# A change to a kernel

A Trainium2 kernel in raw Bass. Each change is traced through the code before it is run; then its result is given, and at the end why.

## The inputs

From the reference program:

~~~python
kernel_name = 'mk_pixart_seq_d4_seqx_r4_d05e4d'
~~~

The reference program's inputs, by name, type and shape:

~~~text
x: float32 [2, 1024, 256]
ctx_1024: float32 [2, 64, 256]
cond_1024: float32 [2, 256]
L0_xcond_Wq: float32 [256, 256]
L0_xcond_bq: float32 [256]
L0_xcond_Wkv: float32 [256, 512]
L0_xcond_bkv: float32 [512]
L0_xcond_Wp: float32 [256, 256]
L0_xcond_bp: float32 [256]
L0_xcond_Wss_q: float32 [256, 512]
L0_xcond_bss_q: float32 [512]
L0_xcond_Wss_kv: float32 [256, 512]
L0_xcond_bss_kv: float32 [512]
L1_xcond_ln_gamma: float32 [256]
L1_xcond_ln_beta: float32 [256]
L1_xcond_Wq: float32 [256, 256]
L1_xcond_Wk: float32 [256, 256]
L1_xcond_Wv: float32 [256, 256]
L1_xcond_router_W: float32 [768, 3]
L1_xcond_router_b: float32 [3]
L1_xcond_e_w1: float32 [3, 768, 512]
L1_xcond_e_b1: float32 [3, 512]
L1_xcond_e_w2: float32 [3, 512, 256]
L1_xcond_e_b2: float32 [3, 256]
L1_xcond_gate_w1: float32 [768, 256]
L1_xcond_gate_b1: float32 [256]
L1_xcond_gate_w2: float32 [256, 256]
L1_xcond_gate_b2: float32 [256]
L1_xcond_out_w: float32 [256, 256]
L1_xcond_out_b: float32 [256]
L2_xcond_W_mod: float32 [256, 1536]
L2_xcond_b_mod: float32 [1536]
L2_xcond_W_qkv: float32 [256, 768]
L2_xcond_b_qkv: float32 [768]
L2_xcond_W_proj: float32 [256, 256]
L2_xcond_b_proj: float32 [256]
L2_xcond_W_qc: float32 [256, 256]
L2_xcond_b_qc: float32 [256]
L2_xcond_W_kvc: float32 [256, 512]
L2_xcond_b_kvc: float32 [512]
L2_xcond_W_cproj: float32 [256, 256]
L2_xcond_b_cproj: float32 [256]
L2_xcond_W_mlp1: float32 [256, 1024]
L2_xcond_b_mlp1: float32 [1024]
L2_xcond_W_mlp2: float32 [1024, 256]
L2_xcond_b_mlp2: float32 [256]
L3_xcond_w_ada: float32 [256, 2304]
L3_xcond_b_ada: float32 [2304]
L3_xcond_w_qkv: float32 [256, 768]
L3_xcond_b_qkv: float32 [768]
L3_xcond_w_so: float32 [256, 256]
L3_xcond_b_so: float32 [256]
L3_xcond_w_q: float32 [256, 256]
L3_xcond_b_q: float32 [256]
L3_xcond_w_kv: float32 [256, 512]
L3_xcond_b_kv: float32 [512]
L3_xcond_w_co: float32 [256, 256]
L3_xcond_b_co: float32 [256]
L3_xcond_w_m1: float32 [256, 2048]
L3_xcond_b_m1: float32 [2048]
L3_xcond_w_m2: float32 [1024, 256]
L3_xcond_b_m2: float32 [256]
~~~

## The kernel

This version passes the check below. Parts that the changes do not touch are left out, as marked.

~~~python
from contextlib import ExitStack
import numpy as np
import concourse.bass as bass
import concourse.mybir as mybir
F32 = mybir.dt.float32
F32R = mybir.dt.float32r
ALU = mybir.AluOpType
ACT = mybir.ActivationFunctionType
X = mybir.AxisListType.X
P = 128
D = 256
KC = D // P
B = 2
# ... lines 14 to 21 left out
S = 64
SHIFT = 64
E = 3
RH = 512
MC = E * RH // P
# ... lines 27 to 37 left out
N_MOD = 38
# ... lines 39 to 41 left out
M_HB = 48
N_MC = 62
# ... lines 44 to 46 left out
C_COND = 118
N_COL = 122
# ... lines 49 to 57 left out
def build(nc, out, g):
    es = ExitStack()
    with es:
        base = (nc.sbuf_base + 63) // 64 * 64
        top = [base]
        def at(name, shape, dt, offset):
            return nc.alloc_sbuf_tensor_at(name, shape, dt, offset=offset)
        def keep(name, shape, dt=F32):
# ... lines 66 to 73 left out
        def sem(name):
            return es.enter_context(nc.semaphore(name))
        ident = keep("ident", [P, P])
# ... lines 77 to 82 left out
        sel3 = keep("sel3", [E, E, P])
        b2 = keep("b2", [E, D])
        vb2 = keep("vb2", [P, D])
        vb3 = keep("vb3", [P, D])
        rb = keep("rb", [P, E])
        colT = keep("colT", [P, N_COL])
        mod2 = keep("mod2", [P, B, N_MC])
        kT2 = keep("kT2", [P, 3, KC, B, S])
        v_ctx2 = keep("v_ctx2", [P, B, 3, HC, 32])
        kw2 = keep("kw2", [P, KC, B, S])
        N_VW = E * RH + D + E
        vw2 = keep("vw2", [S, B, N_VW])
        rc2 = keep("rc2", [P, B, E])
        mod = keep("mod", [P, N_MC])
# ... lines 97 to 99 left out
        rc = keep("rc", [P, E])
        x = keep("x", [P, T, D])
        s_sel = at("s_sel", [P, 4, 4, P], F32, top[0])
# ... lines 103 to 112 left out
        lg = keep("lg", [P, NB, TB, E])
        rm = keep("rm", [P, NB, TB])
        RA = region(40 * 1024 + 64)
        RC1 = region(34 * 1024)
        RC2 = region(24 * 1024)
        RF = region(48 * 1024)
        assert top[0] <= nc.sbuf_usable_end, (top[0], nc.sbuf_usable_end)
        K1 = 1024
        def weights(start, items):
            made, o = [], start
            for name, shape in items:
                made.append(at(name, shape, F32, o))
                o += (int(np.prod(shape[1:])) * 4 + 31) // 32 * 32
            return made, o
        (wq0, wp0, w1, wg1, wr, w2, wg2, wout, wv2, wqk2), e0 = weights(RA, [
            ("wq0", [P, KC, D]), ("wp0", [P, KC, D]), ("w1", [P, E, KC, RH]), ("wg1", [P, KC, D]),
            ("wr", [P, KC, E]), ("w2", [P, MC, D]), ("wg2", [P, KC, D]), ("wout", [P, KC, D]),
            ("wv2", [P, KC, D]), ("wqk2", [P, KC, 2 * D])])
        assert e0 <= RC1
        (wproj, wqc, wcp, wm1, wm2, wqkv3, wso, wq3, wco), e1 = weights(RC1, [
            ("wproj", [P, KC, D]), ("wqc", [P, KC, D]), ("wcp", [P, KC, D]), ("wm1", [P, KC, HID]),
            ("wm2", [P, NC_HID, D]), ("wqkv3", [P, KC, 3 * D]), ("wso", [P, KC, D]), ("wq3", [P, KC, D]),
            ("wco", [P, KC, D])])
# ... lines 136 to 152 stand in the diff
        oT = at("oT", [P, NB, KC, BLK], F32, RF + 8 * K1)
        ring = at("ring", [P, 4, BLK], F32, RF + 16 * K1)
        kblk = at("kblk", [P, KC, HC, S], F32, RF + 16 * K1)
        rs = at("rs", [P, BLK], F32, RF + 20 * K1)
        m8 = at("m8", [P, 2, H, TOPK], F32, RF + 22 * K1)
        prob = at("prob", [P, 2, 1024], F32, RF + 24 * K1)
        probT = at("probT", [P, 2, HC, P], F32, RF + 32 * K1)
        vx = at("vx", [P, HC, 64], F32, RF + 40 * K1)
        o_tok = at("o_tok", [P, 2, D], F32, RF + 42 * K1)
        wprobT = at("wprobT", [P, 2, HC, P], F32, RF + 32 * K1)
        wkblk = at("wkblk", [P, 2, HC, P], F32, RF + 40 * K1)
        vw = at("vw", [S, N_VW], F32, RC2)
        p1T = at("p1T", [S, NB, BLK], F32, RC2 + 8 * K1)
        gT = at("gT", [P, NB, KC, BLK], F32, RC2 + 12 * K1)
        g1 = [at("g1_0", [P, KC, BLK], F32, RC2 + 20 * K1), at("g1_1", [P, KC, BLK], F32, RF + 44 * K1)]
        p1 = at("p1", [P, NB, TB, S], F32, RF + 24 * K1)
        pT = at("pT", [E, NB, BLK], F32, RF + 26 * K1)
        p_bc = at("p_bc", [P, NB, E, BLK], F32, RF + 32 * K1)
        rT = [at("rT_0", [P, KC, BLK], F32, RF + 44 * K1), at("rT_1", [P, KC, BLK], F32, RC2 + 20 * K1)]
        qx = at("qx", [P, 4, L], F32R, RA)
        kx = at("kx", [P, 4, L], F32R, RA + 16 * K1)
        dense = [at(n, [P, L], F32R, o) for n, o in (("q_hi", RC2 + 8 * K1), ("q_lo", RA + 32 * K1),
                                                     ("k_hi", RC2), ("k_lo", RC2 + 4 * K1))]
        v2 = at("v2", [P, T, H * VS + HD], F32, RC2 + 12 * K1)
        pt = at("pt", [P, 8, L], F32, RF + 16 * K1)
        accS = at("accS", [P, 2, BLK], F32, RF + 8 * K1)
        mt = at("mt", [P, T, P], F32, RF + 12 * K1)
        gate3 = [at("gate3_0", [P, 4, BLK], F32, RA), at("gate3_1", [P, 4, BLK], F32, RF + 16 * K1)]
        up3 = [at("up3_0", [P, 4, BLK], F32, RA + 8 * K1), at("up3_1", [P, 4, BLK], F32, RF + 24 * K1)]
        taken = at("taken", [P, 2, H * S], F32, RA + 16 * K1)
        prob3 = at("prob3", [P, 3, H * S], F32, RA + 24 * K1)
# ... lines 184 to 194 stand in the diff
        ln_turned, hT_ready = sem("ln_turned"), sem("hT_ready")
        q_done, qT_ready = sem("q_done"), sem("qT_ready")
        kblk_ready, s_ready, s_read, p_exp, p_turned, pT_ready = (sem(n) for n in (
            "kblk_ready", "s_ready", "s_read", "p_exp", "p_turned", "pT_ready"))
        ts_ready, ts_read, top_marked, top_sub, top_exp, top_ready, tp_turned, tpT_ready, tpv_done, to_ready, to_turned, toT_ready = (sem(n) for n in (
            "ts_ready", "ts_read", "top_marked", "top_sub", "top_exp", "top_ready", "tp_turned", "tpT_ready", "tpv_done", "to_ready", "to_turned", "toT_ready"))
        pv_done, o_ready, o_turned, oT_ready = sem("pv_done"), sem("o_ready"), sem("o_turned"), sem("oT_ready")
        y_done, yT_ready, y_turned, x_final = sem("y_done"), sem("yT_ready"), sem("y_turned"), sem("x_final")
        p1s_done, p1_sub, p1_exp, p1_ready, p1_turned, p1T_ready = (sem(n) for n in (
            "p1s_done", "p1_sub", "p1_exp", "p1_ready", "p1_turned", "p1T_ready"))
        lg_done, lg_sub, lg_exp, lg_ready, lg_turned, pT_made = (sem(n) for n in (
            "lg_done", "lg_sub", "lg_exp", "lg_ready", "lg_turned", "pT_made"))
        g1_done, g1_ready, g2_done, gT_ready, pbc_done, pbc_ready = (sem(n) for n in (
            "g1_done", "g1_ready", "g2_done", "gT_ready", "pbc_done", "pbc_ready"))
        mt_clear, ot_turned, passed = sem("mt_clear"), sem("ot_turned"), sem("passed")
        h1_done, h1_act, h1_ready, w2_done, rT_ready = (sem(n) for n in (
            "h1_done", "h1_act", "h1_ready", "w2_done", "rT_ready"))
        h2_done, h2_ready, w22_done = sem("h2_done"), sem("h2_ready"), sem("w22_done")
        h3_done, h3_read, h3_ready, w32_done = sem("h3_done"), sem("h3_read"), sem("h3_ready"), sem("w32_done")
        v_done, v_ready, v2_clear = sem("v_done"), sem("v_ready"), sem("v2_clear")
        ring_ready, ring_read, spread_read, hi_ready = (sem(n) for n in ("ring_ready", "ring_read", "spread_read", "hi_ready"))
        st_ready, pt_ready, pv2_done, acc_read, mt_ready = (sem(n) for n in (
            "st_ready", "pt_ready", "pv2_done", "acc_read", "mt_ready"))
        qk3_done, qk3_ready, v3_done, v3_ready, v3_clear = (sem(n) for n in (
            "qk3_done", "qk3_ready", "v3_done", "v3_ready", "v3_clear"))
        wk_ready, ws_ready, ws_read, wp_exp, wp_turned, wpT_ready, wpv_done, wo_ready = (sem(n) for n in (
            "wk_ready", "ws_ready", "ws_read", "wp_exp", "wp_turned", "wpT_ready", "wpv_done", "wo_ready"))
# ... lines 222 to 238 stand in the diff
                n = a.shape[0] // P
                if name in ("L0_xcond_bkv", "L2_xcond_b_kvc", "L3_xcond_b_kv"):
# ... lines 241 to 249 stand in the diff
            sp.dma_start(s_sel[:, :, :, :], g["c_sel"]).then_inc(consts_ld, 16)
            sp.dma_start(k_aug[:, :], g["c_k_aug"]).then_inc(consts_ld, 16)
            sp.dma_start(sel3[:, :, :], g["c_sel3"]).then_inc(consts_ld, 16)
            for tile, name, a, z in ((vb2, "L2_xcond_b_qkv", 2 * D, 3 * D), (vb3, "L3_xcond_b_qkv", 2 * D, 3 * D),
                                     (rb, "L1_xcond_router_b", 0, E)):
                sp.dma_start(tile[:, :], g[name][a:z].unsqueeze(0).broadcast_to([P, z - a])).then_inc(consts_ld, 16)
            for i, name in enumerate(("L0_xcond_bkv", "L2_xcond_b_kvc", "L3_xcond_b_kv")):
                sp.dma_start(s_vb[:, i, :], g[name][D:2 * D].unsqueeze(0).broadcast_to([P, D])).then_inc(consts_ld, 16)
            sp.dma_start(b2[:, :], g["L1_xcond_e_b2"]).then_inc(consts_ld, 16)
            def load_ra():
                for tile, name in ((wq0, "L0_xcond_Wq"), (wp0, "L0_xcond_Wp"), (wg2, "L1_xcond_gate_w2"),
                                   (wout, "L1_xcond_out_w")):
                    sp.dma_start(tile[:, :, :], rows(g[name])).then_inc(ra_ld, 16)
                sp.dma_start(wqk2[:, :, :], rows(g["L2_xcond_W_qkv"][:, 0:2 * D])).then_inc(ra_ld, 16)
                sp.dma_start(wv2[:, :, :], rows(g["L2_xcond_W_qkv"][:, 2 * D:3 * D])).then_inc(ra_ld, 16)
                for e in range(E):
                    sp.dma_start(w1[:, e, :, :], rows(g["L1_xcond_e_w1"][e, 0:D, :])).then_inc(ra_ld, 16)
                sp.dma_start(wg1[:, :, :], rows(g["L1_xcond_gate_w1"][0:D, :])).then_inc(ra_ld, 16)
                sp.dma_start(wr[:, :, :], rows(g["L1_xcond_router_W"][0:D, :])).then_inc(ra_ld, 16)
                sp.dma_start(w2[:, :, :], g["L1_xcond_e_w2"].rearrange("e (k p) n -> p (e k) n", p=P)).then_inc(ra_ld, 16)
            load_ra()
            sp.sem_inc(out_stored, 1)
            with sp.Fori(0, B) as b:
                xb = g["x"][b, :, :]
                sp.wait_ge(out_stored, b * 64 + 1)
                sp.dma_start(x[:, 0:TB, :], xb[SHIFT:SHIFT + BLK, :].rearrange("(t p) d -> p t d", p=P)).then_inc(x_ld[0], 16)
                sp.dma_start(x[:, TB:T - 1, :], xb[SHIFT + BLK:L - SHIFT, :].rearrange("(t p) d -> p t d", p=P)).then_inc(x_ld[1], 16)
                sp.dma_start(x[0:SHIFT, T - 1, :], xb[L - SHIFT:L, :]).then_inc(x_ld[1], 16)
                sp.dma_start(x[SHIFT:P, T - 1, :], xb[0:SHIFT, :]).then_inc(x_ld[1], 16)
                sp.wait_ge(ring_read, b * N_SCORE + N_SCORE)
                sp.wait_ge(pv2_done, b * T * NP + T * NP)
                sp.dma_start(w3a[:, :, :], rows(g["L3_xcond_w_m1"])).then_inc(rc2_ld, 16)
                sp.dma_start(w3b[:, :, :], rows(g["L3_xcond_w_m2"])).then_inc(rc2_ld, 16)
                sp.wait_ge(w32_done, b * NB * NC_HID + NC_HID)
                load_ra()
                ob = out[b, :, :]
                sp.wait_ge(x_final, b * NB + 1)
                sp.dma_start(ob[SHIFT:SHIFT + BLK, :].rearrange("(t p) d -> p t d", p=P), x[:, 0:TB, :]).then_inc(out_stored, 16)
                sp.wait_ge(x_final, b * NB + 2)
                sp.dma_start(ob[SHIFT + BLK:L - SHIFT, :].rearrange("(t p) d -> p t d", p=P), x[:, TB:T - 1, :]).then_inc(out_stored, 16)
                sp.dma_start(ob[L - SHIFT:L, :], x[0:SHIFT, T - 1, :]).then_inc(out_stored, 16)
                sp.dma_start(ob[0:SHIFT, :], x[SHIFT:P, T - 1, :]).then_inc(out_stored, 16)
            sp.wait_ge(out_stored, B * 64 + 1)
            sp.wait_ge(ra_ld, (B + 1) * N_RA)
        @block.tensor
        def _(pe):
            def linear(bank, w, m, src):
                for c in range(KC):
                    ins = pe.matmul(ps[:, bank, :], w[:, c, m * P:(m + 1) * P], src[:, c, :],
                                    start=c == 0, stop=c == KC - 1)
                return ins
            def turn_block(k, src, bank=None):
                bank = 4 * k if bank is None else bank
                for c in range(KC):
                    for t in range(TB):
                        ins = pe.transpose(ps[:, bank + c, t * P:(t + 1) * P], src[:, TB * k + t, c * P:(c + 1) * P], ident[:, :])
                return ins
            pe.wait_ge(consts_ld, 14 * 16)
            pe.wait_ge(rows_ld, 28 * 16)
            pe.transpose(ps[:, 0, 0:N_COL], s_rows[0:N_COL, :], ident[0:N_COL, 0:N_COL]).then_inc(set_pe, 1)
            pe.wait_ge(set_dve, 1)
            for v in range(3):
# ... lines 312 to 345 stand in the diff
                    ins = pe.matmul(ps[:, bank, slot * P:(slot + 1) * P], w[:, c, m * P:(m + 1) * P], s_ctxT[:, v, c, :, 0, :],
                                    start=c == 0, stop=c == KC - 1)
                return ins
            for m in range(KC):
                key(0, m, s_kv0, m, 0)
                key(0, KC + m, s_kvc, m, 1)
                key(1, m, s_kv3, m, 2)
                key(1, KC + m, s_k1, m, 2)
                ins = key(2, m, s_v1, m, 2)
            ins.then_inc(set_pe, 1)
            pe.wait_ge(set_dve, 4)
            for i, (bank, w) in enumerate(((3, s_kv0), (6, s_kvc), (7, s_kv3))):
                for b in range(B):
                    for c in range(KC):
                        ins = pe.matmul(ps[:, bank, b * D:(b + 1) * D], s_ctxT[:, i, c, b, :, :].rearrange("p a s -> p (a s)"),
                                        w[:, c, D:2 * D], start=c == 0, stop=c == KC - 1)
            ins.then_inc(set_pe, 1)
            pe.wait_ge(set_dve, 5)
            for i in range(KC):
                for j in range(KC):
                    ins = pe.matmul(ps[:, 0, i * P:(i + 1) * P], s_wqT[:, j, i * P:(i + 1) * P], s_k1T[:, j, :], start=j == 0, stop=j == KC - 1)
            for b in range(B):
                for c in range(KC):
                    lhsT = s_vT[:, c, b * S:(b + 1) * S]
                    st_, sp_ = c == 0, c == KC - 1
                    pe.matmul(ps[0:S, 0, D + b * 4:D + b * 4 + E], lhsT, s_rev[:, c, :], start=st_, stop=sp_)
            for b in range(B):
                for c in range(KC):
                    lhsT = s_vT[:, c, b * S:(b + 1) * S]
                    pe.matmul(ps[0:S, 1, b * D:(b + 1) * D], lhsT, s_gev[:, c, :], start=c == 0, stop=c == KC - 1)
            pe.wait_ge(set_dve, 6)
            for b in range(B):
                for e in range(E):
                    for c in range(KC):
                        lhsT = s_vT[:, c, b * S:(b + 1) * S]
# ... lines 381 to 387 stand in the diff
                    turn_block(k, xhat, bank).then_inc(ln_turned, 1)
                def query(i, k, ln_i, w):
                    pe.wait_ge(hT_ready, b * (2 * N_LN + 2) + ln_i + k + 1)
                    linear(4 * k + 2, w, 0, hT[:, k])
                    linear(4 * k + 3, w, 1, hT[:, k]).then_inc(q_done, 1)
                def residual(i, k, turn, w=None, o_wait=None, src=oT, bank=None):
# ... lines 394 to 398 left out
                    else:
                        bank = 4 * k if bank is None else bank
                        pe.wait_ge(yT_ready, b * 2 * N_RES + 2 * i + k + 1)
                        for t in range(TB):
                            for c in range(KC):
                                ins = pe.transpose(ps[:, bank + t // 2, t % 2 * D + c * P:t % 2 * D + (c + 1) * P],
                                                   yT[:, k, c, t * P:(t + 1) * P], ident[:, :])
                        ins.then_inc(y_turned, 1)
                def context_attention(i):
# ... lines 408 to 419 left out
                    def turn(t):
# ... lines 421 to 423 left out
                        for j in range(HC):
                            ins = pe.transpose(ps[:, 4 + j // 4, j % 4 * P:(j % 4 + 1) * P], prob[:, t % 2, j * P:(j + 1) * P], ident[:, :])
# ... lines 426 to 435 left out
                    def turn_outputs(t):
# ... lines 437 to 439 left out
                        for c in range(KC):
                            ins = pe.transpose(ps[:, 7, t % 2 * D + c * P:t % 2 * D + (c + 1) * P], o_tok[:, t % 2, c * P:(c + 1) * P], ident[:, :])
# ... lines 442 to 548 left out
                def take(sem, n):
# ... lines 550 to 553 left out
                    read_by[place] = sem, n
# ... lines 555 to 605 left out
                def finish(p):
                    bank = take_dve()
                    pe.wait_ge(acc_read, b * NP + p + 1)
                    for j in range(TB):
                        ins = pe.transpose(ps[:, bank, j * P:(j + 1) * P], accS[:, p % 2, j * P:(j + 1) * P], ident[:, :])
# ... lines 611 to 640 left out
                        queries_keys(1, (at_m - 11) // 2)
                        second = uses[1]
                    if u == 5 and p >= 1:
                        finish(p - 1)
                weigh_values(T * NP - 1)
                finish(NP - 1)
                assert uses == [N_RING, N_SCORE]
# ... lines 648 to 653 stand in the diff
                    residual(2, k, True)
                for k in range(NB):
                    ln(3, k)
                for k in range(NB):
                    query(1, k, 8, wqc)
                context_attention(1)
                for k in range(NB):
# ... lines 661 to 847 left out
                        up(n)
                    if n == NC_HID + 2:
                        residual(7, 0, True, bank=6)
                    if n >= NC_HID + 2:
                        down(n - 2)
                residual(7, 1, True, bank=0)
        @block.scalar
# ... lines 855 to 875 stand in the diff
                    ins = act.activation(s_crep[:, c, bb, :], colT[:, col:col + 1].broadcast_to([P, P]), ACT.Copy)
            ins.then_inc(set_act, 1)
            act.wait_ge(set_pe, 2)
            for v in (1, 2):
                for c in range(KC):
# ... lines 881 to 886 stand in the diff
                    act.activation(vw2[:, bb, e * RH:(e + 1) * RH], ps[0:S, 2 + bb * E + e, :], ACT.Copy)
                act.activation(vw2[:, bb, MC * P:MC * P + D], ps[0:S, 1, bb * D:(bb + 1) * D], ACT.Copy)
            act.wait_ge(set_dve, 7)
            for bb in range(B):
                ins = act.activation(vw2[:, bb, MC * P + D:MC * P + D + E], ps[0:S, 0, D + bb * 4:D + bb * 4 + E], ACT.Copy)
            ins.then_inc(set_act, 1)
            act.wait_ge(set_pe, 8)
            act.wait_ge(set_act, 4)
            act.wait_ge(set_dve, 7)
            for tile, name in ((wproj, "L2_xcond_W_proj"), (wqc, "L2_xcond_W_qc"), (wcp, "L2_xcond_W_cproj"),
                               (wm1, "L2_xcond_W_mlp1"), (wm2, "L2_xcond_W_mlp2"), (wqkv3, "L3_xcond_w_qkv"),
                               (wso, "L3_xcond_w_so"), (wq3, "L3_xcond_w_q"), (wco, "L3_xcond_w_co")):
                act.dma_start(tile[:, :, :], rows(g[name])).then_inc(rc1_ld, 16)
            with act.Fori(0, B) as b:
                act.wait_ge(begun, b + 1)
                def ln(i, k, cols, bank=None):
                    bank = 4 * k if bank is None else bank
                    act.wait_ge(ln_turned, b * 2 * N_LN + 2 * i + k + 1)
                    for c in range(KC):
                        if cols is None:
                            ins = act.activation(hT[:, k, c, :], ps[:, bank + c, :], ACT.Copy)
# ... lines 908 to 911 left out
                def query(i, k, col):
                    act.wait_ge(q_done, b * 2 * N_Q + 2 * i + k + 1)
                    for c in range(KC):
                        ins = affine(qT[:, k, c, :], ps[:, 4 * k + 2 + c, :], 1.0, colT[:, col + c:col + c + 1])
# ... lines 916 to 921 left out
                def context_attention(i):
# ... lines 923 to 926 left out
                    def copy(t):
# ... lines 928 to 930 left out
                        act.activation(probT[:, t % 2, :, :], ps[:, 4:6, :].rearrange("p a (j q) -> p (a j) q", q=P), ACT.Copy).then_inc(pT_ready, 1)
                    def outputs(t):
                        act.wait_ge(o_turned, u0 + t + 1)
                        act.activation(oT[:, t // TB, :, t % TB * P:(t % TB + 1) * P], ps[:, 7, t % 2 * D:(t % 2 + 1) * D].rearrange("p (c q) -> p c q", c=KC),
                                       ACT.Copy).then_inc(oT_ready, 1)
# ... lines 936 to 956 left out
                for k in range(NB):
                    act.wait_ge(p1_turned, b * NB + k + 1)
                    act.activation(p1T[:, k, :], ps[0:S, 4 * k, :], ACT.Copy).then_inc(p1T_ready, 1)
# ... lines 960 to 967 left out
                for k in range(NB):
                    act.wait_ge(lg_turned, b * NB + k + 1)
                    act.activation(pT[:, k, :], ps[0:E, 4 * k + 3, :], ACT.Copy).then_inc(pT_made, 1)
# ... lines 971 to 981 left out
                def routed(k):
                    act.wait_ge(w2_done, n0 + k * MC + MC)
# ... lines 984 to 986 left out
                for n in range(NB * MC):
# ... lines 988 to 991 left out
                    act.activation(ring[:, n % 4, :], ps[:, n % 4, :], ACT.Silu, bias=mod[:, M_HB + m:M_HB + m + 1]).then_inc(h1_act, 1)
# ... lines 993 to 1004 left out
                def high_parts(c, qk):
                    col = (C_BQ2, C_BK2)[qk] + c
                    affine(dense[2 * qk][:, :], place(), 1.0, colT[:, col:col + 1]).then_inc(hi_ready, 1)
                def spread(p, qk):
                    if qk == 0:
                        act.activation(qx[:, p % 4, :], place(), ACT.Copy).then_inc(spread_read, 1)
# ... lines 1011 to 1019 left out
                def outputs(p):
# ... lines 1021 to 1023 left out
                    act.activation(accS[:, p % 2, :], ps[:, 7, :], ACT.Copy).then_inc(acc_read, 1)
# ... lines 1025 to 1070 left out
                for n in range(NB * NC_HID):
# ... lines 1072 to 1075 left out
                    act.activation(ring[:, n % 4, :], ps[:, n % 4, :], ACT.Gelu_apprx_tanh, bias=colT[:, C_BM1 + m:C_BM1 + m + 1]).then_inc(h2_ready, 1)
# ... lines 1077 to 1092 left out
                def window_copy(u):
# ... lines 1094 to 1096 left out
                    act.activation(wprobT[:, u % 2, :, :], ps[:, 4:6, :].rearrange("p a (j q) -> p (a j) q", q=P), ACT.Copy).then_inc(wpT_ready, 1)
# ... lines 1098 to 1113 left out
                def top_copy(t):
# ... lines 1115 to 1117 left out
                    act.activation(prob3[:, t % 3, :], ps[:, 0:2, :].rearrange("p a n -> p (a n)"), ACT.Copy).then_inc(ts_read, 1)
# ... lines 1119 to 1121 left out
                def turned(t):
                    for half in range(2):
# ... lines 1124 to 1126 left out
                        act.activation(probT[:, t % 2, 4 * half:4 * half + 4, :], ps[:, 2 + half, :].rearrange("p (j q) -> p j q", q=P), ACT.Copy).then_inc(tpT_ready, 1)
                def outputs3(t):
                    act.wait_ge(to_turned, t0 + t + 1)
                    act.activation(oT[:, t // TB, :, t % TB * P:(t % TB + 1) * P], ps[:, 2, 0:D].rearrange("p (c q) -> p c q", c=KC), ACT.Copy).then_inc(toT_ready, 1)
# ... lines 1131 to 1133 left out
                def hidden(n):
# ... lines 1135 to 1141 left out
                    affine(up3[k][:, m % 4, :], ps[:, 5, :], 1.0, colT[:, col:col + 1]).then_inc(h3_read, 1)
# ... lines 1143 to 1187 left out
        @block.vector
        def _(dve):
            steps = [0]
            def link(ins):
                steps[0] += 1
                ins.then_inc(dve_step, 1)
                dve.wait_ge(dve_step, steps[0])
            dve.wait_ge(ctx_ld, 16)
            link(dve.bn_stats(s_st[:, 0:6], s_ctx[:, :]))
            link(dve.bn_aggr(s_st[:, 6:8], s_st[:, 0:6]))
            dve.tensor_scalar(s_st[:, 8:9], s_st[:, 7:8], EPS5, None, ALU.add)
            dve.tensor_scalar(s_st[:, 9:10], s_st[:, 7:8], EPS6, None, ALU.add).then_inc(ctx_var, 1)
            dve.wait_ge(ctx_rstd, 1)
            for v in range(2):
                dve.tensor_scalar(s_xh[:, v, :], s_ctx[:, :], s_st[:, 6:7], s_st[:, 10 + v:11 + v], ALU.subtract, ALU.mult)
# ... lines 1203 to 1215 stand in the diff
                o = M_BG + KC * i
                ins = dve.tensor_tensor(mod2[:, :, o:o + KC], mod2[:, :, m:m + KC],
                                        colT[:, o:o + KC].unsqueeze(1).broadcast_to([P, B, KC]), ALU.mult)
            link(ins)
            dve.wait_ge(set_pe, 2)
            for c in range(KC):
                for b in range(B):
                    for dup in range(2):
                        ins = dve.tensor_scalar(s_ctxT[:, 0, c, b, dup, :], ps[:, 1, c * P + b * S:c * P + (b + 1) * S],
# ... lines 1225 to 1234 stand in the diff
            for m in range(KC):
                for i, (bank, slot, col) in enumerate(((0, m, C_BK0), (0, KC + m, C_BKC), (1, m, C_BK3C))):
                    dve.tensor_scalar(kT2[:, i, m, :, :], ps[:, bank, slot * P:(slot + 1) * P].rearrange("p (b s) -> p b s", b=B),
                                      colT[:, col + m:col + m + 1], None, ALU.add)
                dve.tensor_copy(s_k1T[:, m, :], ps[:, 1, (KC + m) * P:(KC + m + 1) * P])
                ins = dve.tensor_copy(s_vT[:, m, :], ps[:, 2, m * P:(m + 1) * P])
            ins.then_inc(set_dve, 1)
            dve.wait_ge(set_pe, 7)
            for i, bank in enumerate((3, 6, 7)):
                for b in range(B):
                    for odd in range(2):
                        r = slice(S * odd, S * odd + S)
                        ins = dve.tensor_tensor(v_ctx2[r, b, i, :, HD * odd:HD * odd + HD],
                                                ps[r, bank, b * D:(b + 1) * D].rearrange("p (j c) -> p j c", c=2 * HD)[:, :, HD * odd:HD * odd + HD],
                                                s_vb[r, i, :].rearrange("p (j c) -> p j c", c=2 * HD)[:, :, HD * odd:HD * odd + HD], ALU.add)
            ins.then_inc(set_dve, 1)
            dve.wait_ge(set_pe, 8)
            dve.tensor_copy(kw2[:, :, :, :].rearrange("p i b s -> p i (b s)"), ps[:, 0, 0:KC * P].rearrange("p (i n) -> p i n", i=KC)).then_inc(set_dve, 1)
            dve.wait_ge(set_dve, 7)
            dve.wait_ge(set_act, 4)
            dve.wait_ge(dve_step, steps[0])
            with dve.Fori(0, B) as b:
                dve.sem_clear(dve_step)
                steps[0] = 0
                dve.tensor_copy(mod[:, :], mod2[:, b, :])
# ... lines 1260 to 1262 left out
                dve.tensor_copy(rc[:, :], rc2[:, b, :])
                dve.tensor_copy(vw[:, :], vw2[:, b, :]).then_inc(begun, 1)
                dve.wait_ge(begun, b + 1)
                def statistics(i, k):
                    for t in range(TB):
                        ins = dve.bn_stats(st[:, k, t, :], x[:, TB * k + t, :])
                    link(ins)
                    for t in range(TB):
                        ins = dve.bn_aggr(mv[:, k, t, :], st[:, k, t, :])
                    link(ins)
                    dve.tensor_scalar(ve[:, k, :], mv[:, k, :, 1], EPS5 if i < 2 else EPS6, None, ALU.add).then_inc(ve_ready, 1)
# ... lines 1274 to 1278 left out
                def residual(i, k, bank=None):
                    bank = 4 * k if bank is None else bank
                    dve.wait_ge(y_turned, b * 2 * N_RES + 2 * i + k + 1)
                    return dve.tensor_tensor(x[:, TB * k:TB * (k + 1), :].rearrange("p t d -> p (t d)"),
                                             x[:, TB * k:TB * (k + 1), :].rearrange("p t d -> p (t d)"),
                                             ps[:, bank:bank + 2, :].rearrange("p a n -> p (a n)"), ALU.add)
                def residual_norm(i):
                    link(residual(i, 0))
                    statistics(i + 1, 0)
                    link(residual(i, 1))
# ... lines 1289 to 1291 left out
                def build_keys(i):
# ... lines 1293 to 1296 left out
                    dve.tensor_copy(vx[:, :, 2 * HD:], ones_ctx[:, :].unsqueeze(1).broadcast_to([P, HC, 64 - 2 * HD])).then_inc(kblk_ready, 1)
                def outputs(t, bank, u0, done, turned, ready):
# ... lines 1299 to 1304 left out
                    dve.tensor_tensor(o_tok[:, t % 2, :].rearrange("p (j a d) -> p j a d", j=HC, a=2), o[:, :, 0:2 * HD].rearrange("p j (a d) -> p j a d", a=2),
                                      r.unsqueeze(3).broadcast_to([P, HC, 2, HD]), ALU.mult).then_inc(ready, 1)
                def context_attention(i):
# ... lines 1308 to 1310 left out
                    def centre(t):
# ... lines 1312 to 1315 left out
                        dve.tensor_tensor(prob[:, t % 2, :].rearrange("p (h s) -> p h s", s=S), heads(t),
                                          mx[:, t % 2, :].unsqueeze(2).broadcast_to([P, H, S]), ALU.subtract).then_inc(s_read, 1)
# ... lines 1318 to 1335 left out
                for k in range(NB):
# ... lines 1337 to 1339 left out
                    dve.tensor_tensor(p1[:, k, :, :], sc, r1m[:, k, :].unsqueeze(2).broadcast_to([P, TB, S]), ALU.subtract).then_inc(p1_sub, 1)
                for k in range(NB):
# ... lines 1342 to 1344 left out
                    dve.tensor_tensor(p1[:, k, :, :], p1[:, k, :, :], r1m[:, k, :].unsqueeze(2).broadcast_to([P, TB, S]), ALU.mult).then_inc(p1_ready, 1)
                for k in range(NB):
# ... lines 1347 to 1350 left out
                    dve.tensor_tensor(lg[:, k, :, :], lg[:, k, :, :], rm[:, k, :].unsqueeze(2).broadcast_to([P, TB, E]), ALU.subtract).then_inc(lg_sub, 1)
                for k in range(NB):
# ... lines 1353 to 1355 left out
                    dve.tensor_tensor(lg[:, k, :, :], lg[:, k, :, :], rm[:, k, :].unsqueeze(2).broadcast_to([P, TB, E]), ALU.mult).then_inc(lg_ready, 1)
                dve.wait_ge(pbc_ready, b * NB + NB)
                n0 = b * NB * MC
                for n in range(NB * MC):
                    dve.wait_ge(h1_act, n0 + n + 1)
                    dve.tensor_tensor(ring[:, n % 4, :], ring[:, n % 4, :], p_bc[:, n // MC, n % MC // 4, :], ALU.mult).then_inc(h1_ready, 1)
# ... lines 1362 to 1381 left out
                def low_parts(c, qk):
                    dve.wait_ge(hi_ready, b * 2 * KC + 2 * c + qk + 1)
                    col = (C_BQ2, C_BK2)[qk] + c
                    dve.scalar_tensor_tensor(dense[2 * qk + 1][:, :], place(), colT[:, col:col + 1], dense[2 * qk][:, :].bitcast(F32),
                                             ALU.add, ALU.subtract).then_inc(ring_read, 1)
# ... lines 1387 to 1396 left out
                def add_maxima(p):
                    dve.tensor_tensor(qx[:, p % 4, :], place(), qx[:, p % 4, :].bitcast(F32), ALU.add).then_inc(ring_read, 1)
# ... lines 1399 to 1449 left out
                def window_centre(u):
# ... lines 1451 to 1455 left out
                    dve.tensor_tensor(prob[:, u % 2, :].rearrange("p (h s) -> p h s", s=P), sc,
                                      mx[:, u % 2, 0:HC].unsqueeze(2).broadcast_to([P, HC, P]), ALU.subtract).then_inc(ws_read, 1)
# ... lines 1458 to 1511 left out
                def add(k, bank):
                    link(residual(6, k, bank))
# ... lines 1514 to 1534 left out
                add(0, 6)
# ... lines 1536 to 1559 left out
                add(1, 2)
                times(7)
                normalise(7, 1)
                for n in range(NC_HID, 2 * NC_HID):
                    times(n)
                    if n == NC_HID + 1:
                        residual(7, 0, 6).then_inc(x_final, 1)
                residual(7, 1, 0).then_inc(x_final, 1)
# ... lines 1568 to 1573 stand in the diff
            pool.tensor_tensor(s_st[:, 10:12], s_st[:, 8:10], minus_half[:, 0:2], ALU.pow).then_inc(ctx_rstd, 1)
            with pool.Fori(0, B) as b:
                def ln(i, blocks=range(NB)):
                    for k in blocks:
                        pool.wait_ge(ve_ready, b * 2 * N_LN + 2 * i + k + 1)
                        pool.tensor_tensor(rstd[:, k, :], ve[:, k, :], minus_half[:, :], ALU.pow).then_inc(rstd_ready, 1)
                ln(0)
# ... lines 1581 to 1598 left out
                for u in range(N_UNIT):
# ... lines 1600 to 1604 left out
                    pool.tensor_tensor(wkblk[:, u % 2, :, :], kT3[:, t // TB, c, t % TB * P:(t % TB + 1) * P].unsqueeze(1).broadcast_to([P, HC, P]),
                                       head_mask[:, :].unsqueeze(2).broadcast_to([P, HC, P]), ALU.mult).then_inc(wk_ready, 1)
                ln(6)
                t0 = b * T
                def centre(t):
                    pool.wait_ge(top_marked, t0 + t + 1)
                    sc = prob3[:, t % 3, :].rearrange("p (h s) -> p h s", s=S)
                    pool.tensor_tensor(sc, sc, m8[:, t % 2, :, 0].unsqueeze(2).broadcast_to([P, H, S]), ALU.subtract).then_inc(top_sub, 1)
# ... lines 1613 to 1618 left out
def constants():
# ... lines 1620 to 1627 left out
    for pp in range(4):
        for e in range(2):
            r = 32 * pp + HD * e + d
            for part, places in enumerate(((0, 2), (1,), (0, 1), (2,))):
# ... lines 1632 to 1652 left out
~~~

## The check

Each version is built for the chip and then run in the instruction-level simulator with its race detector on. The run must end, and the outputs must be finite and agree with the reference within bounds. A version can fail by a data race, a semaphore race, a deadlock, NaN or inf, wrong values, a read of memory that it has not written, or a refusal by the build. The simulator fills memory that was never written with NaN and refuses most reads of bytes that still belong to an earlier tile.

## Change 1, to the kernel above

~~~diff
--- before.py
+++ after.py
@@ -136,17 +136,20 @@
         assert e1 <= RC2
         (w3a, w3b), e2 = weights(RC2, [("w3a", [P, KC, 2 * HID]), ("w3b", [P, NC_HID, D])])
         assert e2 <= RF
-        (s_ss_q, s_ss_kv, s_mod, s_ada, s_kv0, s_q1, s_k1, s_v1, s_ev, s_an, s_gev, s_gan, s_rev, s_ran, s_kvc, s_kv3,
-         s_rows, s_ctx, s_xh, s_ctxT, s_k1T, s_wqT, s_vT, s_crep, s_vb, s_silu, s_st), e3 = weights(RC1, [
-             ("s_ss_q", [P, KC, 2 * D]), ("s_ss_kv", [P, KC, 2 * D]), ("s_mod", [P, KC, 6 * D]),
+        (s_mrow01, s_mrow2, s_ss_q, s_ss_kv, s_mod, s_ada, s_kv0, s_q1, s_k1, s_v1, s_ev, s_an, s_gev, s_gan, s_rev, s_ran, s_kvc, s_kv3,
+         s_rows, s_ctxT, s_k1T, s_wqT, s_vT, s_crep, s_vb, s_silu, s_cond, s_st), e3 = weights(RC1, [
+             ("s_mrow01", [P, 2, 512]), ("s_mrow2", [P, 512]), ("s_ss_q", [P, KC, 2 * D]), ("s_ss_kv", [P, KC, 2 * D]), ("s_mod", [P, KC, 6 * D]),
              ("s_ada", [P, KC, 9 * D]), ("s_kv0", [P, KC, 2 * D]), ("s_q1", [P, KC, D]), ("s_k1", [P, KC, D]),
              ("s_v1", [P, KC, D]), ("s_ev", [P, E, KC, RH]), ("s_an", [P, E, KC, RH]), ("s_gev", [P, KC, D]),
              ("s_gan", [P, KC, D]), ("s_rev", [P, KC, E]), ("s_ran", [P, KC, E]), ("s_kvc", [P, KC, 2 * D]),
-             ("s_kv3", [P, KC, 2 * D]), ("s_rows", [P, P]), ("s_ctx", [P, D]), ("s_xh", [P, 3, D]),
+             ("s_kv3", [P, KC, 2 * D]), ("s_rows", [P, P]),
              ("s_ctxT", [P, 3, KC, B, 2, S]), ("s_k1T", [P, KC, B * S]), ("s_wqT", [P, KC, D]),
-             ("s_vT", [P, KC, B * S]), ("s_crep", [P, KC, B, P]), ("s_vb", [P, 3, D]), ("s_silu", [P, B * KC]),
+             ("s_vT", [P, KC, B * S]), ("s_crep", [P, KC, B, P]), ("s_vb", [P, 3, D]), ("s_silu", [P, KC, 32]), ("s_cond", [P, KC, 32]),
              ("s_st", [P, 16])])
-        assert e3 <= top[0], (e3, top[0])
+        assert e3 <= nc.sbuf_usable_end, e3
+        s_ctx = at("s_ctx", [P, D], F32, RC1)
+        s_xh = at("s_xh", [P, 3, D], F32, RC1 + K1)
+        s_mrow = [s_mrow01[:, 0], s_mrow01[:, 1], s_mrow2, s_mrow01[:, 0]]
         xhat = at("xhat", [P, T, D], F32, RF)
         yT = at("yT", [P, NB, KC, BLK], F32, RF)
         qT = at("qT", [P, NB, KC, BLK], F32, RF + 8 * K1)
@@ -184,11 +187,12 @@
         v3 = at("v3", [P, T, H, 32], F32, RA)
         kT3 = at("kT3", [P, NB, KC, BLK], F32, RA + 16 * K1)
         ps = es.enter_context(nc.psum_tensor("ps", [P, 8, 512], F32))
-        consts_ld, rows_ld, ctx_ld = sem("consts_ld"), sem("rows_ld"), sem("ctx_ld")
+        consts_ld, ident_ld, rows_ld, ctx_ld = sem("consts_ld"), sem("ident_ld"), sem("rows_ld"), sem("ctx_ld")
         s_mod_ld, s_kv_ld, s_l1_ld, rc1_ld = sem("s_mod_ld"), sem("s_kv_ld"), sem("s_l1_ld"), sem("rc1_ld")
         ra_ld, rc2_ld, out_stored = sem("ra_ld"), sem("rc2_ld"), sem("out_stored")
         x_ld = [sem("x_ld0"), sem("x_ld1")]
         set_pe, set_act, set_dve, set_pool = sem("set_pe"), sem("set_act"), sem("set_dve"), sem("set_pool")
+        mrow_done, mrow_copied = sem("mrow_done"), sem("mrow_copied")
         dve_step, ctx_var, ctx_rstd = sem("dve_step"), sem("ctx_var"), sem("ctx_rstd")
         begun = sem("begun")
         ve_ready, rstd_ready, xhat_ready = sem("ve_ready"), sem("rstd_ready"), sem("xhat_ready")
@@ -222,17 +226,15 @@
         block = es.enter_context(nc.Block())
         def rows(a):
             return a.rearrange("(k p) n -> p k n", p=P)
-        @block.sync
-        def _(sp):
-            sp.dma_start(s_ctx[:, :], g["ctx_1024"].rearrange("b s d -> (b s) d")).then_inc(ctx_ld, 16)
-            sp.dma_start(ident[:, :], g["c_ident"]).then_inc(consts_ld, 16)
+        vectors = ("L0_xcond_bss_q", "L0_xcond_bss_kv", "L2_xcond_b_mod", "L3_xcond_b_ada", "L2_xcond_b_proj",
+                   "L2_xcond_b_mlp2", "L3_xcond_b_so", "L3_xcond_b_co", "L3_xcond_b_m2", "L1_xcond_e_b1",
+                   "L1_xcond_gate_b1", "L0_xcond_bq", "L0_xcond_bp", "L0_xcond_bkv", "L1_xcond_ln_gamma",
+                   "L1_xcond_ln_beta", "L1_xcond_gate_b2", "L1_xcond_out_b", "L2_xcond_b_qkv", "L2_xcond_b_qc",
+                   "L2_xcond_b_kvc", "L2_xcond_b_cproj", "L2_xcond_b_mlp1", "L3_xcond_b_qkv", "L3_xcond_b_q",
+                   "L3_xcond_b_kv", "L3_xcond_b_m1", "cond_1024")
+        def load_rows(eng, first, last):
             r = 0
-            for name in ("L0_xcond_bss_q", "L0_xcond_bss_kv", "L2_xcond_b_mod", "L3_xcond_b_ada", "L2_xcond_b_proj",
-                         "L2_xcond_b_mlp2", "L3_xcond_b_so", "L3_xcond_b_co", "L3_xcond_b_m2", "L1_xcond_e_b1",
-                         "L1_xcond_gate_b1", "L0_xcond_bq", "L0_xcond_bp", "L0_xcond_bkv", "L1_xcond_ln_gamma",
-                         "L1_xcond_ln_beta", "L1_xcond_gate_b2", "L1_xcond_out_b", "L2_xcond_b_qkv", "L2_xcond_b_qc",
-                         "L2_xcond_b_kvc", "L2_xcond_b_cproj", "L2_xcond_b_mlp1", "L3_xcond_b_qkv", "L3_xcond_b_q",
-                         "L3_xcond_b_kv", "L3_xcond_b_m1", "cond_1024"):
+            for i, name in enumerate(vectors):
                 a = g[name]
                 if len(a.shape) == 2:
                     a = a.rearrange("e n -> (e n)")
@@ -241,9 +243,23 @@
                     n = KC
                 if name in ("L2_xcond_b_qkv", "L3_xcond_b_qkv"):
                     n = 2 * KC
-                sp.dma_start(s_rows[r:r + n, :], a[0:n * P].rearrange("(n p) -> n p", p=P)).then_inc(rows_ld, 16)
+                if first <= i < last:
+                    eng.dma_start(s_rows[r:r + n, :], a[0:n * P].rearrange("(n p) -> n p", p=P)).then_inc(rows_ld, 16)
                 r += n
             assert r == N_COL
+        @block.sync
+        def _(sp):
+            sp.dma_start(s_ctx[:, :], g["ctx_1024"].rearrange("b s d -> (b s) d")).then_inc(ctx_ld, 16)
+            sp.dma_start(ident[:, :], g["c_ident"]).then_inc(ident_ld, 16)
+            load_rows(sp, 0, 16)
+            for tile, name in ((s_q1, "L1_xcond_Wq"), (s_k1, "L1_xcond_Wk"), (s_v1, "L1_xcond_Wv")):
+                sp.dma_start(tile[:, :, :], rows(g[name])).then_inc(s_l1_ld, 16)
+            for e in range(E):
+                sp.dma_start(s_ev[:, e, :, :], rows(g["L1_xcond_e_w1"][e, D:2 * D, :])).then_inc(s_l1_ld, 16)
+                sp.dma_start(s_an[:, e, :, :], rows(g["L1_xcond_e_w1"][e, 2 * D:3 * D, :])).then_inc(s_l1_ld, 16)
+            for tile, name, part in ((s_gev, "L1_xcond_gate_w1", 1), (s_gan, "L1_xcond_gate_w1", 2),
+                                     (s_rev, "L1_xcond_router_W", 1), (s_ran, "L1_xcond_router_W", 2)):
+                sp.dma_start(tile[:, :, :], rows(g[name][part * D:(part + 1) * D, :])).then_inc(s_l1_ld, 16)
             sp.dma_start(head_mask[:, :], g["c_head_mask"]).then_inc(consts_ld, 16)
             sp.dma_start(ones_ctx[:, :], g["c_ones_ctx"]).then_inc(consts_ld, 16)
             sp.dma_start(ones_win[:, :, :], g["c_ones_win"]).then_inc(consts_ld, 16)
@@ -312,34 +328,42 @@
                 for c in range(KC):
                     ins = pe.transpose(ps[:, 1 + v, c * P:(c + 1) * P], s_xh[:, v, c * P:(c + 1) * P], ident[:, :])
             ins.then_inc(set_pe, 1)
+            def as_rows(bank, w512, cond):
+                for c in range(KC):
+                    for i, w in enumerate(w512):
+                        ins = pe.matmul(ps[32 * i:32 * i + 32, bank, 0:w.shape[2]], cond[:, c, :], w[:, c, :], start=c == 0, stop=c == KC - 1)
+                ins.then_inc(mrow_done, 1)
+            def as_columns(bank, r, w512):
+                for q in range(4):
+                    n = 32 * sum(w.shape[2] > P * q for w in w512)
+                    ins = pe.transpose(ps[:, bank, q * P:q * P + n], s_mrow[r][0:n, q * P:(q + 1) * P], ident[0:n, 0:n])
+                return ins
             pe.wait_ge(s_mod_ld, 4 * 16)
             pe.wait_ge(set_act, 1)
-            silu = s_silu[:, :].rearrange("p (b c) -> p c b", c=KC)
-            n = 0
-            for w, chunks in ((s_ss_q, 4), (s_ss_kv, 4), (s_mod, 12), (s_ada, 18)):
-                for m in range(chunks):
-                    for c in range(KC):
-                        ins = pe.matmul(ps[:, 4, n * B:(n + 1) * B], w[:, c, m * P:(m + 1) * P], silu[:, c, :],
-                                        start=c == 0, stop=c == KC - 1)
-                    n += 1
+            lots = [w[:, :, o:min(o + 512, w.shape[2])] for w in (s_ss_q, s_ss_kv, s_mod, s_ada) for o in range(0, w.shape[2], 512)]
+            lots = [lots[0:4], lots[4:8], lots[8:]]
+            for r in range(3):
+                as_rows(4 + r, lots[r], s_silu)
+            for r in range(3):
+                pe.wait_ge(mrow_copied, r + 1)
+                ins = as_columns(4 + r, r, lots[r])
             ins.then_inc(set_pe, 1)
             pe.wait_ge(s_l1_ld, 13 * 16)
             pe.wait_ge(set_act, 2)
-            cond = colT[:, C_COND:C_COND + B * KC].rearrange("p (b c) -> p c b", c=KC)
-            for m in range(MC + KC):
-                for c in range(KC):
-                    w = s_an[:, m // 4, c, m % 4 * P:(m % 4 + 1) * P] if m < MC else s_gan[:, c, (m - MC) * P:(m - MC + 1) * P]
-                    ins = pe.matmul(ps[:, 5, m * B:(m + 1) * B], w, cond[:, c, :], start=c == 0, stop=c == KC - 1)
+            anchor = [s_an[:, e] for e in range(E)] + [s_gan]
+            as_rows(7, anchor, s_cond)
+            pe.wait_ge(mrow_copied, 4)
+            as_columns(7, 3, anchor)
             for b in range(B):
                 for c in range(KC):
-                    ins = pe.matmul(ps[:, 5, 64 + b * 4:64 + b * 4 + E], s_crep[:, c, b, :], s_ran[:, c, :], start=c == 0, stop=c == KC - 1)
+                    ins = pe.matmul(ps[:, 7, 480 + b * 4:480 + b * 4 + E], s_crep[:, c, b, :], s_ran[:, c, :], start=c == 0, stop=c == KC - 1)
             ins.then_inc(set_pe, 1)
+            pe.wait_ge(set_dve, 3)
             for i in range(KC):
                 for j in range(KC):
                     ins = pe.transpose(ps[:, 6, (j * KC + i) * P:(j * KC + i + 1) * P], s_q1[:, i, j * P:(j + 1) * P], ident[:, :])
             ins.then_inc(set_pe, 1)
             pe.wait_ge(s_kv_ld, 3 * 16)
-            pe.wait_ge(set_dve, 3)
             pe.wait_ge(set_act, 3)
             def key(bank, slot, w, m, v):
                 for c in range(KC):
@@ -381,7 +405,6 @@
                         ins = pe.matmul(ps[0:S, 2 + b * E + e, :], lhsT, s_ev[:, e, c, :], start=c == 0, stop=c == KC - 1)
             ins.then_inc(set_pe, 1)
             pe.wait_ge(set_dve, 7)
-            pe.wait_ge(rc1_ld, 9 * 16)
             with pe.Fori(0, B) as b:
                 def ln(i, k, bank=None):
                     pe.wait_ge(xhat_ready, b * 2 * N_LN + 2 * i + k + 1)
@@ -648,6 +671,7 @@
                 for k in range(NB):
                     pe.wait_ge(ring_read, b * N_SCORE + N_SCORE)
                     turn_block(k, xhat).then_inc(ot_turned, 1)
+                pe.wait_ge(rc1_ld, 9 * 16)
                 for k in range(NB):
                     residual(2, k, False, wproj, (hT_ready, b * (2 * N_LN + 2) + 6 + k + 1), hT)
                 for k in range(NB):
@@ -855,21 +879,17 @@
         def _(act):
             def affine(dst, src, scale, bias):
                 return act.activation(dst, src, ACT.Identity, bias=bias, scale=scale)
+            load_rows(act, 16, len(vectors))
             for tile, name in ((s_ss_q, "L0_xcond_Wss_q"), (s_ss_kv, "L0_xcond_Wss_kv"), (s_mod, "L2_xcond_W_mod"),
                                (s_ada, "L3_xcond_w_ada")):
                 act.dma_start(tile[:, :, :], rows(g[name])).then_inc(s_mod_ld, 16)
             for tile, name in ((s_kv0, "L0_xcond_Wkv"), (s_kvc, "L2_xcond_W_kvc"), (s_kv3, "L3_xcond_w_kv")):
                 act.dma_start(tile[:, :, :], rows(g[name])).then_inc(s_kv_ld, 16)
-            for tile, name in ((s_q1, "L1_xcond_Wq"), (s_k1, "L1_xcond_Wk"), (s_v1, "L1_xcond_Wv")):
-                act.dma_start(tile[:, :, :], rows(g[name])).then_inc(s_l1_ld, 16)
-            for e in range(E):
-                act.dma_start(s_ev[:, e, :, :], rows(g["L1_xcond_e_w1"][e, D:2 * D, :])).then_inc(s_l1_ld, 16)
-                act.dma_start(s_an[:, e, :, :], rows(g["L1_xcond_e_w1"][e, 2 * D:3 * D, :])).then_inc(s_l1_ld, 16)
-            for tile, name, part in ((s_gev, "L1_xcond_gate_w1", 1), (s_gan, "L1_xcond_gate_w1", 2),
-                                     (s_rev, "L1_xcond_router_W", 1), (s_ran, "L1_xcond_router_W", 2)):
-                act.dma_start(tile[:, :, :], rows(g[name][part * D:(part + 1) * D, :])).then_inc(s_l1_ld, 16)
             act.wait_ge(set_dve, 2)
-            act.activation(s_silu[:, :], colT[:, C_COND:C_COND + B * KC], ACT.Silu).then_inc(set_act, 1)
+            act.wait_ge(set_pool, 1)
+            cond = colT[:, C_COND:C_COND + B * KC].rearrange("p (b c) -> p c b", c=KC)
+            act.activation(s_silu[:, :, 0:B], cond, ACT.Silu).then_inc(set_act, 1)
+            act.activation(s_cond[:, :, 0:B], cond, ACT.Copy)
             for bb in range(B):
                 for c in range(KC):
                     col = C_COND + bb * KC + c
@@ -881,6 +901,11 @@
                     for dup in range(2):
                         ins = act.activation(s_ctxT[:, v, c, :, dup, :], ps[:, 1 + v, c * P:(c + 1) * P].rearrange("p (b s) -> p b s", b=B), ACT.Copy)
             ins.then_inc(set_act, 1)
+            for r, parts in enumerate((((P, 0, 512),), ((P, 0, 512),), ((64, 0, 256), (32, 256, 512)), ((P, 0, 256), (96, 256, 512)))):
+                act.wait_ge(mrow_done, r + 1)
+                for n, o, z in parts:
+                    ins = act.activation(s_mrow[r][0:n, o:z], ps[0:n, 4 + r, o:z], ACT.Copy)
+                ins.then_inc(mrow_copied, 1)
             act.wait_ge(set_pe, 8)
             for bb in range(B):
                 for e in range(E):
@@ -1203,13 +1228,21 @@
             dve.tensor_copy(s_xh[:, 2, :], s_ctx[:, :]).then_inc(set_dve, 1)
             dve.wait_ge(set_pe, 1)
             dve.tensor_copy(colT[:, :], ps[:, 0, 0:N_COL]).then_inc(set_dve, 1)
-            dve.wait_ge(consts_ld, 14 * 16)
+            dve.wait_ge(consts_ld, 13 * 16)
             dve.tensor_copy(sel[:, :, :, :], s_sel[:, :, :, :])
             link(dve.memset(v_ctx2[:, :, :, :, :], 0.0))
             dve.wait_ge(set_dve, 2)
             dve.wait_ge(set_pe, 3)
-            link(dve.tensor_tensor(mod2[:, :, 0:N_MOD], ps[:, 4, 0:N_MOD * B].rearrange("p (n b) -> p b n", b=B),
-                                   colT[:, 0:N_MOD].unsqueeze(1).broadcast_to([P, B, N_MOD]), ALU.add))
+            def plus_biases(first, bank, lot, lots, chunks):
+                n = lots * chunks
+                rows = ps[:, bank, :].rearrange("p (q i s) -> p s i q", q=4, i=4)
+                return dve.tensor_tensor(mod2[:, :, first:first + n].rearrange("p b (i q) -> p b i q", q=chunks),
+                                         rows[:, 0:B, lot:lot + lots, 0:chunks],
+                                         colT[:, first:first + n].rearrange("p (i q) -> p i q", q=chunks).unsqueeze(1).broadcast_to([P, B, lots, chunks]), ALU.add)
+            plus_biases(0, 4, 0, 4, 4)
+            plus_biases(16, 5, 0, 4, 4)
+            plus_biases(32, 6, 0, 1, 4)
+            link(plus_biases(36, 6, 1, 1, 2))
             for m in SCALES:
                 ins = dve.tensor_scalar(mod2[:, :, m:m + KC], mod2[:, :, m:m + KC], 1.0, None, ALU.add)
             for i, m in enumerate(GATED):
@@ -1225,10 +1258,10 @@
                                                 mod2[:, b, M_SC_KV + c:M_SC_KV + c + 1], mod2[:, b, M_SH_KV + c:M_SH_KV + c + 1], ALU.mult, ALU.add)
             ins.then_inc(set_dve, 1)
             dve.wait_ge(set_pe, 4)
-            dve.tensor_tensor(mod2[:, :, M_HB:N_MC], ps[:, 5, 0:(N_MC - M_HB) * B].rearrange("p (n b) -> p b n", b=B),
-                              colT[:, M_HB:N_MC].unsqueeze(1).broadcast_to([P, B, N_MC - M_HB]), ALU.add)
+            plus_biases(M_HB, 7, 0, E, RH // P)
+            plus_biases(M_HB + MC, 7, E, 1, KC)
             for b in range(B):
-                dve.tensor_tensor(rc2[:, b, :], ps[:, 5, 64 + 4 * b:64 + 4 * b + E], rb[:, :], ALU.add)
+                dve.tensor_tensor(rc2[:, b, :], ps[:, 7, 480 + 4 * b:480 + 4 * b + E], rb[:, :], ALU.add)
             dve.wait_ge(set_pe, 5)
             dve.tensor_copy(s_wqT[:, :, :].rearrange("p j i -> p (j i)"), ps[:, 6, :]).then_inc(set_dve, 1)
             dve.wait_ge(set_pe, 6)
@@ -1568,6 +1601,8 @@
                 dve.wait_ge(x_final, b * NB + NB)
         @block.gpsimd
         def _(pool):
+            pool.memset(s_silu[:, :, :], 0.0)
+            pool.memset(s_cond[:, :, :], 0.0)
             pool.memset(minus_half[:, :], -0.5).then_inc(set_pool, 1)
             pool.wait_ge(set_pool, 1)
             pool.wait_ge(ctx_var, 1)
~~~

### Trace

1. The diff, hunk by hunk.
 - Set-up tiles: `s_mrow01`, `s_mrow2`, `s_cond` are new. `s_silu` becomes [P, KC, 32]. `s_ctx` and `s_xh` move onto RC1, over `s_mrow01`. The bound on `e3` changes.
 - Semaphores: `ident_ld`, `mrow_done`, `mrow_copied` are new.
 - Sync queue: the vector rows become `load_rows`, split 0..16 on SP and 16..28 on ACT. `ident` signals `ident_ld` in place of `consts_ld`. The 13 `s_l1_ld` loads move here.
 - PE: modulation is built as rows in banks 4 to 6 and anchors in bank 7, then turned. The `set_dve, 3` wait moves up and the `rc1_ld` wait moves into the loop.
 - ACT: a `set_pool` wait, `s_silu`, `s_cond`, and four row copies.
 - DVE: its `consts_ld` wait becomes 13*16, `plus_biases` is added, and `rc2` reads bank 7 at column 480.
 - Pool: two memsets are added before `minus_half`.

2. Space. `s_ctx` fills 1024 bytes and `s_xh` 3072, exactly the 4096 of `s_mrow01`. The list from RC1 sums as follows:
 - rows 6144, ss 8192, mod 12288, ada 18432, kv0 4096;
 - q1/k1/v1 6144, ev and an 24576, gev and gan 4096, rev and ran 64, kvc and kv3 8192;
 - s_rows 512, ctxT 6144, k1T 1024, wqT 2048, vT 1024, crep 2048, vb 3072;
 - silu and cond 512, st 64.

 The total is 108672 bytes. The regions RC1, RC2 and RF hold 106 KiB = 108544, so `e3` runs about 128 bytes past `top[0]`. RF is the last region, so no tile lies there, and the new assert tests `sbuf_usable_end`. The absolute `top[0]` depends on lines left out, so the slack cannot be formed.

3. Does the aliasing lose `s_xh`? ACT writes `s_mrow[0]` after `mrow_done` >= 1, which a PE matmul raises after the transposes of `s_xh`. The Trainium skill's TensorE page says matmuls complete in program order. The DVE readers of `s_ctx` precede `set_dve` 1, for which PE waits. `s_mrow[3]` reuses `s_mrow[0]` only after `mrow_done` 4, behind `as_columns(4, 0, …)` on the same engine. Each reuse therefore has an ordering line.

4. Lots. Widths 512, 512, 1536, 2304 give 1+1+3+5 = 10 pieces, split 4, 4, 2, the last piece 256 wide. Their 4+4+12+18 = 38 chunks match `N_MOD`. The biases at 0, 16, 32, 36 follow the same order: 16 + 16 + 4 + 2. Anchors take 48..59 and `s_gan` 60..61, which ends at `N_MC` = 62.

5. Accumulation with four open groups in one bank: does one `start` clear another? The writes land at partitions 0, 32, 64, 96, one quadrant each. The Trainium skill's PSUM page has the zero region as bank times quadrants written, so the groups stay independent.

6. Unwritten reads. For r=2, ACT reads (64, 0:256) and (32, 256:512), matching widths 256 and 512. For r=3 it reads (128, 0:256) and (96, 256:512), matching `s_gan` at partition 96. The turned columns reach 384+96 = 480 in bank 7, and the router columns begin at 480. Columns 2..31 of `s_silu` and `s_cond` are zeroed by Pool, and ACT waits `set_pool, 1` before writing columns 0 and 1. PE waits `set_act` 1 for `s_silu` and 2 for `s_cond`. Nothing here is read before it is written.

7. Banks. PE rewrites bank 4+r only after `mrow_copied` >= r+1. Bank 6 takes the `s_q1` transposes after `set_dve` >= 3, which DVE raises after reading bank 6 in `plus_biases`. `plus_biases` has three free dims per operand and one PSUM input, as the printed `o_tok` multiply also has three free dims.

8. Load counts. `s_l1_ld` gets 3 + 6 + 4 = 13, and PE waits `13 * 16`. `rows_ld` gets 16 + 12 = 28 over two queues, and PE waits for the full `28 * 16`. The `rc1_ld` wait now stands before the first `wproj` use.

9. `consts_ld` after the change. Its increments on the sync queue are:
 - `head_mask`, `ones_ctx`, `ones_win`: 3;
 - `s_sel`, `k_aug`, `sel3`: 3;
 - `vb2`, `vb3`, `rb`: 3;
 - three slices of `s_vb`: 3;
 - `b2`: 1.

 That makes 13 loads and a final value of 208. Before the change `ident` was the fourteenth, giving 224. DVE was altered to match: `dve.wait_ge(consts_ld, 13 * 16)`.

10. Who else waits on it? The tensor block opens with `pe.wait_ge(consts_ld, 14 * 16)`, then `pe.wait_ge(rows_ld, 28 * 16)`, then the first transpose. Does a hunk touch that line? One hunk ends at old line 249 (`ones_win`), and the next begins at old 312, inside the `s_xh` transposes. The offset is +16 at both ends (9 to 23 lines after +2, then 312 to 328), so nothing between changed. The wait still asks for 224.

11. Can another increment lift it? The sync block is printed whole from the hunk to its end, and `load_ra` and the loop raise `ra_ld`, `x_ld`, `rc2_ld`, `out_stored`. ACT's opening loads raise `rows_ld`, `s_mod_ld`, `s_kv_ld`. No printed line adds the missing 16. Also, no printed wait reads `ident_ld`, so the new semaphore replaces nothing on PE.

12. Consequence. PE stops at its first instruction with `consts_ld` at 208. `set_pe` stays 0. DVE passes the LayerNorm steps, then blocks at `dve.wait_ge(set_pe, 1)`. ACT blocks at `dve`'s `set_dve` 2. Pool raises `ctx_rstd` and then waits on `ve_ready` inside its loop. SP starts the first `x` loads and blocks on `ring_read`. No engine can move.

13. Weighing. The stuck PE wait is certain on every schedule and comes before any of the new row work executes. The data mapping, the accumulation groups and the aliases traced clean. The space margin at the end of SBUF is the one earlier risk, small and not computable. The forecast is a deadlock at PE's `consts_ld` wait.

Verdict before the run: it deadlocks (chance of passing: 3 in 100).

### Result

The version deadlocked.

~~~text
DeadlockException: Deadlock detected!
simulate(): machine quiescent with 9 timeline(s) still parked — deadlock:
  The program has branches, so an instruction said to be still to come may never run.
  Core 0: PE is stuck at I-320 (EventSemaphore, just before kernel.py:325): consts_ld (Sem100) is 208 and must be >= 224. Everything found on this core that adds to it has run; SP I-226 (DMACopy, kernel.py:274) is the last in program order.
  Core 0: ACT is stuck at I-5083 (EventSemaphore, just before kernel.py:891): set_dve (Sem115) is 1 and must be >= 2. DVE I-7398 (TensorCopy, kernel.py:1230) would add 1, but DVE is stuck at it; 5 more instructions would add to it.
  Core 0: DVE is stuck at I-7398 (TensorCopy, kernel.py:1230): set_pe (Sem113) is 0 and must be >= 1. PE I-321 (Matmult, kernel.py:325) would add 1, but comes 1 instruction after I-320, where PE is stuck; 7 more instructions would add to it.
  Core 0: PL is stuck at I-9768 (TensorTensor, kernel.py:1614): ve_ready (Sem123) is 0 and must be >= 1. DVE I-7530 (TensorScalarPtr, kernel.py:1306) would add 1, but comes 84 instructions after I-7398, where DVE is stuck; 15 more instructions would add to it.
  Core 0: SP is stuck at I-9971 (FusedRegOps, just before kernel.py:297): ring_read (Sem193) is 0 and must be >= 148. DVE I-7908 (TensorScalarPtr, kernel.py:1418) would a
~~~

## Trying a fix

Steps 9 to 11 found it: PE's line reports `consts_ld` at 208 against 224, which is 13 loads against `14 * 16`. `ident` moved to `ident_ld`, and no printed line waits for that. PE's opening wait must name `ident_ld`; the other lines follow from PE.

~~~diff
--- before.py
+++ after.py
@@ -321,5 +321,5 @@
                         ins = pe.transpose(ps[:, bank + c, t * P:(t + 1) * P], src[:, TB * k + t, c * P:(c + 1) * P], ident[:, :])
                 return ins
-            pe.wait_ge(consts_ld, 14 * 16)
+            pe.wait_ge(ident_ld, 16)
             pe.wait_ge(rows_ld, 28 * 16)
             pe.transpose(ps[:, 0, 0:N_COL], s_rows[0:N_COL, :], ident[0:N_COL, 0:N_COL]).then_inc(set_pe, 1)
~~~

`ident` is the one load that raises `ident_ld`, so 16 is reached, and the first transposes need only `ident` and `s_rows`. The other constants reach PE through DVE: it waits for all 13 loads before raising `set_dve` to 3, and PE waits for 3 before the batch loop. The build got past the space assert. The main risk is a fault in the row and column work, which has not run yet, though its indices and waits trace clean. Chance of passing: 88 in 100.

The patched version passed the check.

The run confirms that all engines reach the end, with no race reported and outputs within bounds; the patched version was not run on a chip. The patch cures the fault: PE waits for `ident`, which its first transposes read, and for no other load on `consts_ld` at that point. Of those transposes only the very first reads `s_rows`; the ones that follow read `s_xh`, for which PE waits at `set_dve` 1. It keeps the whole change and gives up nothing. The printed code shows no second wait to mend, since DVE already asks for `13 * 16`. The row and column work also ran here for the first time, but no run tested its hunks one by one.

## Why change 1 failed

The rule comes from the code: a wait above the total of all increments that can reach its semaphore never ends. Before the change `ident` was the fourteenth load on `consts_ld`, so PE's one opening wait covered it and its total was met. A chip would hang too (not run); the Trainium skill's page on debugging hangs lists an unsatisfiable semaphore wait as a usual cause.

The trace in hindsight. The forecast was right, by the real cause. Steps 9 to 12 decided it and hold: the recount of the loads, the stretch between hunks shown unaltered by the equal offset of +16 at both ends, and the five stuck waits foreseen, which match those in the message.

Step 2's sum and the load counts of step 8 recount as well. Step 2's open doubt is settled by the result: the program reached the simulator, so the bound on `e3` held. The row mapping and aliases of steps 3 to 7 were not reached in the failing run; the patched version contains those lines unchanged and passed.

To carry over. When one load is moved to a new semaphore, recount what remains on the old one and compare it with every wait on that semaphore on every engine, and check that every read of the loaded tile is still ordered after the load's completion, as by a wait on the new name, on the reading engine or through another.
